# Perceiver layer, expert phase: reloads of the down-projection tails split between two DMA queues, round counts packed into two words for the tensor engine, and an early Silu on the scalar engine

A Trainium2 kernel in raw Bass, reviewed for correctness before it was run.

## The reference

~~~python
import numpy as np
import jax
import jax.numpy as jnp
def _softmax(x, axis=-1):
    return jax.nn.softmax(x, axis=axis)
def _gelu(x):
    return jax.nn.gelu(x, approximate=True)
def _silu(x):
    return jax.nn.silu(x)
def _sigmoid(x):
    return jax.nn.sigmoid(x)
def _layernorm(x, axis=-1, eps=1e-05):
    m = jnp.mean(x, axis=axis, keepdims=True)
    v = jnp.var(x, axis=axis, keepdims=True)
    return (x - m) / jnp.sqrt(v + eps)
def _scatter_add(tgt, idx, src, axis=0):
    return tgt.at[idx].add(src)
def _segment_sum(src, seg, n):
    return jax.ops.segment_sum(src, seg, n)
kernel_name = 'mk_perceiver_d1_seqx_r4_5efe26'
def setup_inputs(seed: int=0):
    np.random.seed(seed)
    _w = jnp.asarray
    def _rec_inputs():
        import jax
        import jax.numpy as jnp
        _rk = jax.random.key(seed)
        x = -0.000125 + 0.9999 * jax.random.normal(jax.random.fold_in(_rk, 1), (1, 256, 512), jnp.float32)
        _lenS = 256 - jax.random.randint(jax.random.fold_in(_rk, 7), (1,), 0, max(1, 256 // 4) + 1, jnp.int32)
        _lenS2 = 4096 - jax.random.randint(jax.random.fold_in(_rk, 8), (1,), 0, max(1, 4096 // 4) + 1, jnp.int32)
        _ctx_2048P = jax.random.normal(jax.random.fold_in(_rk, 11), (1, 16, 512), jnp.float32)
        _ctx_2048c = jax.random.dirichlet(jax.random.fold_in(_rk, 511), 0.3 * jnp.ones((16,), jnp.float32), (1, 4096))
        _ctx_2048t = jnp.einsum('bsk,bkd->bsd', _ctx_2048c, _ctx_2048P)
        _ctx_2048t = _ctx_2048t * jax.lax.rsqrt(jnp.mean(jnp.square(_ctx_2048t)) + 1e-12) * 0.953939
        ctx_2048 = -0.000514642 + 1.00011 * (_ctx_2048t + 0.3 * jax.random.normal(jax.random.fold_in(_rk, 611), (1, 4096, 512), jnp.float32))
        _validS = jnp.arange(256)[None, :] < _lenS[:, None]
        _validS2 = jnp.arange(4096)[None, :] < _lenS2[:, None]
        _causal = jnp.tril(jnp.ones((256, 256), dtype=bool))
        mask_BxS2_bk0 = jnp.logical_not(jnp.broadcast_to(_validS2[:, :], (1, 4096)))
        return (x, ctx_2048, mask_BxS2_bk0)
    x, ctx_2048, mask_BxS2_bk0 = _rec_inputs()
    def _L0_xattn_setup():
        import jax, jax.numpy as jnp
        import numpy as np
        key = jax.random.key(seed)
        k1, k2, k3 = jax.random.split(key, 3)
        B, S, D, M = (8, 512, 512, 128)
        hidden_states = jax.random.normal(k1, (B, S, D), dtype=jnp.float32)
        memory_tokens = jax.random.normal(k2, (B, M, D), dtype=jnp.float32)
        memory_mask = jax.random.randint(k3, (B, M), 0, 2).astype(jnp.bool_)
        return {'hidden_states': hidden_states, 'memory_tokens': memory_tokens, 'memory_mask': memory_mask}
    _L0_xattn_all = _L0_xattn_setup()
    _L0_xattn_in = {k: v for k, v in _L0_xattn_all.items() if k in ()}
    del _L0_xattn_all
    def _L0_attn_setup():
        import jax, jax.numpy as jnp
        import numpy as np
        NUM_HEADS = 16
        ROPE_BASE = 10000.0
        QK_GAIN_INIT = 12.0
        EPS = 1e-06
        ROPE_MASK = jnp.asarray(np.tile([1.0, 0.0], NUM_HEADS // 2), dtype=jnp.float32)
        def _rope_cos_sin(seqlen, head_dim, dtype):
            half = head_dim // 2
            inv_freq = ROPE_BASE ** (-jnp.arange(0, half, dtype=jnp.float32) / half)
            theta = jnp.arange(seqlen, dtype=jnp.float32)[:, None] * inv_freq[None, :]
            return (jnp.cos(theta).astype(dtype), jnp.sin(theta).astype(dtype))
        def _apply_rope(t, cos, sin):
            d2 = t.shape[-1] // 2
            t1, t2 = (t[..., :d2], t[..., d2:])
            c = cos[None, :, None, :]
            s = sin[None, :, None, :]
            return jnp.concatenate([t1 * c - t2 * s, t1 * s + t2 * c], axis=-1)
        def _unit_norm(t):
            return t * jax.lax.rsqrt(jnp.sum(t * t, axis=-1, keepdims=True) + EPS)
        key = jax.random.key(seed)
        k0, k1, k2 = jax.random.split(key, 3)
        B, S, Dm = (2, 512, 512)
        x = jax.random.normal(k0, (B, S, Dm), dtype=jnp.float32)
        w_qkv = jax.random.normal(k1, (Dm, 3 * Dm), dtype=jnp.float32) * Dm ** (-0.5)
        w_out = jax.random.normal(k2, (Dm, Dm), dtype=jnp.float32) * Dm ** (-0.5)
        q_gain = jnp.full((NUM_HEADS,), QK_GAIN_INIT, dtype=jnp.float32)
        return {'x': x, 'w_qkv': w_qkv, 'w_out': w_out, 'q_gain': q_gain}
    _L0_attn_all = _L0_attn_setup()
    _L0_attn_in = {k: v for k, v in _L0_attn_all.items() if k in ('w_qkv', 'w_out', 'q_gain')}
    del _L0_attn_all
    def _L0_ffn_setup():
        import jax, jax.numpy as jnp
        import numpy as np
        B, S, H, I, E, K = (2, 256, 512, 192, 64, 8)
        key = jax.random.key(seed)
        ks = jax.random.split(key, 5)
        lecun = lambda k, shape, fan_in: jax.random.normal(k, shape, jnp.float32) / np.sqrt(fan_in).astype(np.float32)
        return {'hidden_states': jax.random.normal(ks[0], (B, S, H), jnp.float32), 'gate_w': lecun(ks[1], (H, E), H), 'gate_proj_w': lecun(ks[2], (E, H, I), H), 'up_proj_w': lecun(ks[3], (E, H, I), H), 'down_proj_w': lecun(ks[4], (E, I, H), I)}
    _L0_ffn_all = _L0_ffn_setup()
    _L0_ffn_in = {k: v for k, v in _L0_ffn_all.items() if k in ('gate_w', 'gate_proj_w', 'up_proj_w', 'down_proj_w')}
    del _L0_ffn_all
    return {'x': x, 'ctx_2048': ctx_2048, 'mask_BxS2_bk0': mask_BxS2_bk0, 'L0_attn_w_qkv': _L0_attn_in['w_qkv'], 'L0_attn_w_out': _L0_attn_in['w_out'], 'L0_attn_q_gain': _L0_attn_in['q_gain'], 'L0_ffn_gate_w': _L0_ffn_in['gate_w'], 'L0_ffn_gate_proj_w': _L0_ffn_in['gate_proj_w'], 'L0_ffn_up_proj_w': _L0_ffn_in['up_proj_w'], 'L0_ffn_down_proj_w': _L0_ffn_in['down_proj_w']}
def reference(x, ctx_2048, mask_BxS2_bk0, L0_attn_w_qkv, L0_attn_w_out, L0_attn_q_gain, L0_ffn_gate_w, L0_ffn_gate_proj_w, L0_ffn_up_proj_w, L0_ffn_down_proj_w):
    import jax
    import jax.numpy as jnp
    def _L0_xattn_ref(hidden_states, memory_tokens, memory_mask):
        import jax, jax.numpy as jnp
        import numpy as np
        B, S, D = hidden_states.shape
        scale = 1.0 / jnp.sqrt(jnp.asarray(D, hidden_states.dtype))
        scores = jnp.einsum('bsd,bmd->bsm', hidden_states, memory_tokens) * scale
        neg_inf = jnp.asarray(-1e+30, scores.dtype)
        scores = jnp.where(memory_mask[:, None, :], scores, neg_inf)
        attn = jax.nn.softmax(scores, axis=-1)
        readout = jnp.einsum('bsm,bmd->bsd', attn, memory_tokens)
        valid_b = jnp.any(memory_mask, axis=-1)
        out = jnp.where(valid_b[:, None, None], readout, jnp.zeros_like(readout))
        return out
    def _L0_attn_ref(x, w_qkv, w_out, q_gain):
        import jax, jax.numpy as jnp
        import numpy as np
        NUM_HEADS = 16
        ROPE_BASE = 10000.0
        QK_GAIN_INIT = 12.0
        EPS = 1e-06
        ROPE_MASK = jnp.asarray(np.tile([1.0, 0.0], NUM_HEADS // 2), dtype=jnp.float32)
        def _rope_cos_sin(seqlen, head_dim, dtype):
            half = head_dim // 2
            inv_freq = ROPE_BASE ** (-jnp.arange(0, half, dtype=jnp.float32) / half)
            theta = jnp.arange(seqlen, dtype=jnp.float32)[:, None] * inv_freq[None, :]
            return (jnp.cos(theta).astype(dtype), jnp.sin(theta).astype(dtype))
        def _apply_rope(t, cos, sin):
            d2 = t.shape[-1] // 2
            t1, t2 = (t[..., :d2], t[..., d2:])
            c = cos[None, :, None, :]
            s = sin[None, :, None, :]
            return jnp.concatenate([t1 * c - t2 * s, t1 * s + t2 * c], axis=-1)
        def _unit_norm(t):
            return t * jax.lax.rsqrt(jnp.sum(t * t, axis=-1, keepdims=True) + EPS)
        B, S, Dm = x.shape
        H = NUM_HEADS
        D = Dm // H
        qkv = (x @ w_qkv).reshape(B, S, 3, H, D)
        q, k, v = (qkv[:, :, 0], qkv[:, :, 1], qkv[:, :, 2])
        q = _unit_norm(q)
        k = _unit_norm(k)
        cos, sin = _rope_cos_sin(S, D, x.dtype)
        m = ROPE_MASK[None, None, :, None]
        q = m * _apply_rope(q, cos, sin) + (1.0 - m) * q
        k = m * _apply_rope(k, cos, sin) + (1.0 - m) * k
        logits = jnp.einsum('bshd,bthd->bhst', q, k) * q_gain[None, :, None, None]
        causal = jnp.tril(jnp.ones((S, S), dtype=bool))
        logits = jnp.where(causal[None, None], logits, jnp.finfo(logits.dtype).min)
        attn = jax.nn.softmax(logits, axis=-1)
        y = jnp.einsum('bhst,bthd->bshd', attn, v).reshape(B, S, Dm)
        return y @ w_out
    def _L0_ffn_ref(hidden_states, gate_w, gate_proj_w, up_proj_w, down_proj_w):
        import jax, jax.numpy as jnp
        import numpy as np
        B, S, H, I, E, K = (2, 256, 512, 192, 64, 8)
        b, s, h = hidden_states.shape
        x = hidden_states.reshape(-1, h)
        router_logits = x @ gate_w
        routing_weights, selected = jax.lax.top_k(router_logits, K)
        routing_weights = jax.nn.softmax(routing_weights, axis=-1)
        flat_sel = selected.reshape(-1)
        order = jnp.argsort(flat_sel)
        hidden_sorted = jnp.repeat(x, K, axis=0)[order]
        group_sizes = jnp.zeros((E,), jnp.int32).at[flat_sel].add(1)
        gate = jax.lax.ragged_dot(hidden_sorted, gate_proj_w, group_sizes)
        up = jax.lax.ragged_dot(hidden_sorted, up_proj_w, group_sizes)
        down = jax.lax.ragged_dot(jax.nn.silu(gate) * up, down_proj_w, group_sizes)
        unsort = jnp.argsort(order)
        out = down[unsort].reshape(-1, K, h)
        out = jnp.sum(out * routing_weights[..., None], axis=1)
        return out.reshape(b, s, h)
    x = x + _L0_xattn_ref(_layernorm(x, axis=-1), ctx_2048, mask_BxS2_bk0)
    x = x + _L0_attn_ref(_layernorm(x, axis=-1), L0_attn_w_qkv, L0_attn_w_out, L0_attn_q_gain)
    x = x + _L0_ffn_ref(_layernorm(x, axis=-1), L0_ffn_gate_w, L0_ffn_gate_proj_w, L0_ffn_up_proj_w, L0_ffn_down_proj_w)
    return x
_drawn_inputs = setup_inputs
def setup_inputs(seed=0):
    import zlib
    import numpy as np
    out = dict(_drawn_inputs(seed))
    spreads = {'L0_attn_q_gain': (12.0, 0.2)}
    factors = {}
    for name, (base, spread) in spreads.items():
        noise = np.random.default_rng([zlib.crc32(name.encode()), seed]).standard_normal(out[name].shape)
        drawn = base * np.exp(spread * noise) if base else spread * noise
        out[name] = jnp.asarray(drawn.astype(out[name].dtype))
    for name, factor in factors.items():
        out[name] = (out[name] * factor).astype(out[name].dtype)
    return out
~~~

## The kernel before

This version passed the check below.

Parts that the change does not touch are left out, as marked.

~~~python
import numpy as np
import concourse.bass as bass
from concourse import mybir
from contextlib import ExitStack
F32 = mybir.dt.float32
BF16 = mybir.dt.bfloat16
F32R = mybir.dt.float32r
I32 = mybir.dt.int32
U8 = mybir.dt.uint8
ALU = mybir.AluOpType
ACT = mybir.ActivationFunctionType
AX = mybir.AxisListType
P = 128
TOK, D = 256, 512
TH = TOK // P
DC = D // P
MEM = 4096
GRP = 512
NG = MEM // GRP
KC = GRP // P
HEADS, HD = 16, 32
HG = 4
EXP_N, TOPK, INTER = 64, 8, 192
TEAM = 4
TEAMS = EXP_N // TEAM
BLK = P // TEAM
RING = 4
LAPS = TEAMS // RING
EARLY = 3
FIXED = EARLY * TEAM
LATE = TEAMS - EARLY
AHEAD = 20000
MAIN_I = P
TAIL_I = INTER - MAIN_I
EPS_LN, EPS_UNIT = 1e-5, 1e-6
XSCALE = float(1.0 / np.sqrt(np.float32(D)))
BIG = 1e30
LOWEST = -3.0e38
def perceiver(nc, x, ctxm, mask, w_qkv, w_out, q_gain, gate_w, gate_proj, up_proj, down_proj,
              rope_cs, out):
    es = ExitStack()
    with es:
        def sb(name, shape, dt=F32):
            return es.enter_context(nc.sbuf_tensor(name, shape, dt))
        def sem(name):
            return es.enter_context(nc.semaphore(name))
        psum = es.enter_context(nc.psum_tensor("psum", [P, 8, 512], F32))
        bank = [psum[:, i, :] for i in range(8)]
        ident = sb("ident", [P, P])
        ident_b = sb("ident_b", [P, P], BF16)
        causal_b = sb("causal_b", [P, 3, P], BF16)
        order_row = sb("order_row", [EXP_N, EXP_N])
        order_col = sb("order_col", [EXP_N, 1])
        turn_row = sb("turn_row", [EXP_N, EXP_N])
        slot_no = sb("slot_no", [P, TOK // BLK, BLK])
        ones_b = sb("ones_b", [P, P], BF16)
        ones_f = sb("ones_f", [P, HD])
        later_b = sb("later_b", [P, TH, TOK], BF16)
        col_i = sb("col_i", [P, 1])
        row8 = sb("row8", [NG, NG])
        x_sb = sb("x_sb", [P, TH, D])
        xn = sb("xn", [P, TH, D])
        xnT = sb("xnT", [P, DC, TOK])
        stats = sb("stats", [P, TH, 6])
        meanvar = sb("meanvar", [P, TH, 2])
        rstd = sb("rstd", [P, TH])
        var_eps = sb("var_eps", [P, TH])
# ... lines 68 to 77 left out
        before = sb("before", [NG, 1])
        plan = sb("plan", [1, 16], I32)
        any_valid = sb("any_valid", [P, 1])
        GU_W = DC * INTER
        DOWN_AT = 2 * GU_W
        TAIL_AT = DOWN_AT + D
        SLOT_W = TAIL_AT + D // 2
        TEAM_W = TEAM * SLOT_W
# ... lines 86 to 102 left out
        LAST = EARLY * TEAM_W
        END = RING * TEAM_W + 7168
# ... lines 105 to 160 left out
        a_scale = sb("a_scale", [P, TH])
        place_T = sb("place_T", [P, TOK], F32R)
        y_parts = sb("y_parts", [P, 2, D], F32R)
        w_slot = sb("w_slot", [P, 1])
# ... lines 165 to 168 left out
        head_r = sb("head_r", [P, TH, 2 * HEADS])
        head_t = sb("head_t", [P, TH, 2 * HEADS])
        q_neg = sb("q_neg", [P, TH, HEADS])
        s_max = sb("s_max", [P, 2, TH * 4])
        s_nmax = sb("s_nmax", [P, 2, TH * 4])
        logits = sb("logits", [P, TH, EXP_N])
        top8 = sb("top8", [P, TH, 8])
        cut = sb("cut", [P, TH, EXP_N])
        ntop = sb("ntop", [P, TH])
        rsum = sb("rsum", [P, TH])
        turns = sb("turns", [1, EXP_N], I32)
        cnt_i = sb("cnt_i", [1, TEAMS], I32)
        rounds = sb("rounds", [1, TEAMS], I32)
        s_x = sem("x_loaded")
        s_mask = sem("mask_loaded")
        s_const = sem("constants_ready")
        s_gpc = sem("gpsimd_chain")
        s_dve = sem("dve_chain")
        s_dvl = sem("dve_loop_chain")
        s_flag = sem("flags_ready")
        s_pos = sem("positions_ready")
        s_pick = sem("pick_ready")
        s_list = sem("list_in_psum")
        s_plan = sem("plan_ready")
        s_xn = sem("normed_ready")
# ... lines 194 to 236 left out
        s_x2 = sem("x2_ready")
        s_lg = sem("logits_in_psum")
        s_tv = sem("top_values_ready")
        s_ex = sem("router_exp_ready")
        s_ch = sem("chosen_ready")
        s_rw = sem("router_weights_ready")
        s_rank = sem("ranks_in_psum")
        s_num = sem("sizes_in_psum")
        s_flp = sem("tables_flipped_in_psum")
        s_flc = sem("tables_flipped")
        s_tnp = sem("tables_in_turn_order_in_psum")
        s_tn = sem("tables_in_turn_order")
        s_pk0 = sem("first_pick_written")
        s_xp1 = sem("first_parts_ready")
        s_xr1 = sem("first_rest_ready")
        s_xp2 = sem("second_parts_ready")
        s_xp = sem("third_parts_ready")
        s_trn = sem("turn_table_ready")
        s_lst = sem("turn_lists_in_psum")
        s_cnt = sem("turns_and_rounds_ready")
        s_rk = sem("rank_table_ready")
        s_ap = sem("rank_less_slot_ready")
        s_pk = sem("pick_written")
        s_mx = sem("mix_written")
        s_mtp = sem("mixT_in_psum")
        s_mt = sem("mixT_ready")
        s_xg = sem("gathered_in_psum")
        s_xgc = sem("gathered_ready")
        s_w = [sem(f"weights_loaded_{r}") for r in range(RING)]
        s_gu = sem("gate_up_in_psum")
        s_si = sem("silu_ready")
        s_h = sem("hidden_ready")
        s_htp = sem("hiddenT_in_psum")
        s_ht = sem("hiddenT_ready")
        s_y = sem("expert_out_in_psum")
        s_ws = sem("slot_weight_ready")
        s_yh = sem("weighted_out_first_part")
# ... lines 274 to 279 left out
        QK_BANKS = (6, 7, 0, 1)
        PT_BANKS = (6, 7, 0)
        class Chain:
            def __init__(self, eng, s, base=0):
                self.eng, self.s, self.base, self.n = eng, s, base, 0
            def step(self, ins, wait=True):
                self.n += 1
                ins.then_inc(self.s, 1)
                if wait:
                    self.wait()
            def wait(self):
                self.eng.wait_ge(self.s, self.base + self.n)
        ctx_rows = ctxm[0].rearrange("(g c p) d -> g p c d", g=NG, p=P)
        @block.sync
        def _(sp):
            sp.dma_start(mask_u8[:, :], mask[0].rearrange("(g n) -> g n", g=NG)).then_inc(s_mask, 16)
            sp.dma_start(x_sb[:, :, :], x[0].rearrange("(h p) d -> p h d", p=P)).then_inc(s_x, 16)
            sp.wait_ge(s_plan, 1)
            n = sp.value_load(plan[0:1, 15:16], min_val=1, max_val=NG // 2)
            with sp.Fori(0, n) as i:
                pair = [sp.value_load(plan[0:1, bass.ds(i * 2 + j, 1)], min_val=0, max_val=NG - 1) for j in range(2)]
                sp.wait_ge(s_o, 2 * i + 2)
                for j, g in enumerate(pair):
                    sp.dma_start(ctx[:, j], ctx_rows[g]).then_inc(s_ctx[j], 16)
            sp.dma_start(wqkv_sb, w_qkv.rearrange("(p c) n -> p c n", c=DC)).then_inc(s_wq, 16)
            sp.dma_start(wout_sb, w_out.rearrange("(c p) n -> p c n", c=DC)).then_inc(s_wo, 16)
            sp.dma_start(gate_sb[:, :, :], gate_w.rearrange("(p c) n -> p c n", c=DC)).then_inc(s_gw, 16)
            def team_of(q):
                return [sp.value_load(turns[0:1, bass.ds(q * TEAM + j, 1)], min_val=0, max_val=EXP_N - 1) for j in range(TEAM)]
            def load_team(team, r):
                for j, e in enumerate(team):
                    lane = ring[r][:, j]
                    for dst, src in ((lane[:, 0:GU_W], gate_proj[bass.ds(e, 1)].rearrange("e (p c) n -> p (e c n)", c=DC)),
                                     (lane[:, GU_W:DOWN_AT], up_proj[bass.ds(e, 1)].rearrange("e (p c) n -> p (e c n)", c=DC)),
                                     (lane[:, DOWN_AT:TAIL_AT], down_proj[bass.ds(e, 1), 0:MAIN_I].rearrange("e r n -> (e r) n")),
                                     (lane[0:TAIL_I, TAIL_AT:SLOT_W], down_proj[bass.ds(e, 1), MAIN_I:, 0:D // 2].rearrange("e r n -> (e r) n")),
                                     (lane[TAIL_I:, TAIL_AT:SLOT_W], down_proj[bass.ds(e, 1), MAIN_I:, D // 2:].rearrange("e r n -> (e r) n"))):
                        sp.dma_start(dst, src).then_inc(s_w[r], 16)
            for r in range(EARLY - 1):
                load_team(range(r * TEAM, (r + 1) * TEAM), r)
            sp.wait_ge(s_x1, 2)
            load_team(range((EARLY - 1) * TEAM, EARLY * TEAM), EARLY - 1)
            sp.wait_ge(s_op, 2)
            sp.wait_ge(s_cnt, 2)
            load_team(team_of(EARLY), EARLY)
            done = sp.alloc_register("sp_done")
            sp.reg_mov(done, 0)
            def reload(q, r):
                count = sp.value_load(rounds[0:1, bass.ds(q - RING, 1)], min_val=1, max_val=TOK // BLK)
                sp.reg_add(done, done, count)
                team = team_of(q)
                sp.wait_ge(s_y, sp.snap(done))
                load_team(team, r)
            with sp.Fori(1, LAPS) as lap:
                for r in range(RING):
                    reload(lap * RING + r, r)
            for h in range(TH):
                sp.wait_ge(s_fin, h + 1)
                sp.dma_start(out[0, h * P:(h + 1) * P, :], x_sb[:, h]).then_inc(s_out, 16)
            sp.wait_ge(s_out, 32)
        def inverse_root(dve, ch, y, v, t):
            yi, vi = y.bitcast(I32), v.bitcast(I32)
            ch.step(dve.tensor_scalar(yi, vi, 1, None, ALU.logical_shift_right))
            ch.step(dve.tensor_scalar(yi, yi, -1.0, float(0x5F3759DF), ALU.mult, ALU.add))
            for _ in range(3):
                ch.step(dve.tensor_tensor(t, y, y, ALU.mult))
                ch.step(dve.scalar_tensor_tensor(t, t, -0.5, v, ALU.mult, ALU.mult))
                ch.step(dve.scalar_tensor_tensor(y, t, 1.5, y, ALU.add, ALU.mult))
        def rotate(eng, ch, h, src, dst, parts):
            cos = cs_sb[:, h, 0, :].unsqueeze(1).to_broadcast([P, HEADS // 2, HD // 2])
            sin = cs_sb[:, h, 1, :].unsqueeze(1).to_broadcast([P, HEADS // 2, HD // 2])
            pairs, out = (t.rearrange("p (a d) -> p a d", d=2 * HD) for t in (src, dst))
            t1, t2 = pairs[:, :, 0:HD // 2], pairs[:, :, HD // 2:HD]
            bits = [parts[:, n].rearrange("p (a d) -> p a d", d=HD // 2) for n in range(4)]
            for bit, t, f in zip(bits, (t1, t2, t1, t2), (cos, sin, sin, cos)):
                ch.step(eng.tensor_tensor(bit, t, f, ALU.mult), wait=False)
            ch.wait()
            ch.step(eng.tensor_tensor(out[:, :, 0:HD // 2], bits[0], bits[1], ALU.subtract), wait=False)
            return eng.tensor_tensor(out[:, :, HD // 2:HD], bits[2], bits[3], ALU.add)
        def half_norm(dve, ch, h):
            v, u, z = var_eps[:, h:h + 1], root_t[:, h:h + 1], rstd[:, h:h + 1]
# ... lines 361 to 380 left out
        def _(pool):
            ch = Chain(pool, s_gpc)
            ch.step(pool.memset(ident[:, :], 0.0), wait=False)
            ch.step(pool.memset(ones_b[:, :], 1.0), wait=False)
            ch.step(pool.memset(ident_b[:, :], 0.0), wait=False)
            ch.step(pool.memset(causal_b[:, :, :], 0.0), wait=False)
            ch.step(pool.memset(later_b[:, :, :], 1.0), wait=True)
            pool.affine_select(out=ident[:, :], in_=ident[:, :], compare_op=ALU.not_equal, fill=1.0,
                               base=0, pattern=[[-1, P]], channel_multiplier=1).then_inc(s_const, 1)
            pool.affine_select(out=later_b[:, :, :], in_=later_b[:, :, :], compare_op=ALU.is_gt, fill=0.0,
                               base=0, pattern=[[-P, TH], [1, TOK]], channel_multiplier=-1).then_inc(s_const, 1)
            pool.iota(col_i[:, :], pattern=[[0, 1]], base=0, channel_multiplier=1,
                      allow_small_or_imprecise_dtypes=True).then_inc(s_const, 1)
# ... lines 394 to 435 left out
            pool.wait_ge(s_rw, 1)
            pool.wait_ge(s_cnt, 2)
            step = pool.alloc_register("pool_step")
            pool.reg_mov(step, 0)
            def rounds_of(q, table):
                count = pool.value_load(rounds[0:1, bass.ds(q, 1)], min_val=1, max_val=TOK // BLK)
                cols = bass.ds(q * TEAM, TEAM)
                def over_slots(t):
                    return t[:, :, cols].unsqueeze(3).to_broadcast([P, TH, TEAM, BLK])
                with pool.Fori(0, count) as r:
                    v = pool.snap(step)
                    slots = slot_no[:, bass.ds(r, 1), :].unsqueeze(1).to_broadcast([P, TH, TEAM, BLK])
                    pool.wait_ge(s_pk, v + 1)
                    pool.tensor_tensor(apart, over_slots(table[:, 1]), slots, ALU.subtract).then_inc(s_ap, 1)
                    pool.wait_ge(s_pk, v + 2)
                    pool.wait_ge(s_mtp, v + 1)
                    pool.tensor_tensor(mix_t, pick_t, over_slots(table[:, 0]), ALU.mult).then_inc(s_mx, 1)
                    pool.reg_add(step, step, 1)
            with pool.Fori(0, EARLY) as q:
                rounds_of(q, rw_rank)
            pool.wait_ge(s_tn, 1)
            with pool.Fori(EARLY, TEAMS) as q:
                rounds_of(q, turned)
            pool.wait_ge(s_pk, pool.snap(step) + 1)
            pool.tensor_tensor(apart, apart, apart, ALU.subtract).then_inc(s_ap, 1)
        @block.vector
        def _(dve):
            ch = Chain(dve, s_dve)
            dve.memset(place_T[:, :].bitcast(F32), 0.0).then_inc(s_mt, 1)
            dve.memset(y_parts[:, :, :].bitcast(F32), 0.0).then_inc(s_yl, 1)
            for h in range(TH):
                dve.memset(bank[4 + 2 * h], 0.0).then_inc(s_o, 1)
            ch.step(dve.memset(o_acc, 0.0), wait=False)
            ch.step(dve.memset(alpha[:, :], 0.0), wait=False)
            ch.step(dve.memset(l_run[:, :], 0.0), wait=False)
            ch.step(dve.memset(m_run[:, :], LOWEST), wait=False)
            dve.wait_ge(s_const, 4)
            ch.step(dve.tensor_copy(col_b[:, :], col_i[0:EXP_N, :]), wait=False)
            dve.wait_ge(s_mask, 16)
            dve.tensor_reduce(flag_b[:, :], mask_u8[:, :], AX.X, ALU.max).then_inc(s_flag, 1)
            dve.wait_ge(s_flag, 1)
            ch.step(dve.tensor_copy(flag[:, :], flag_b[:, :]), wait=False)
            ch.step(dve.tensor_scalar(bias8[:, :], mask_u8[:, :], 1.0, BIG, ALU.subtract, ALU.mult))
            dve.wait_ge(s_pos, 1)
            ch.step(dve.tensor_scalar(after[:, :], col_i[0:NG, :], bank[2][0:NG, 1:2], bank[2][0:NG, 0:1], ALU.add, ALU.subtract))
            ch.step(dve.tensor_scalar(before[:, :], bank[2][0:NG, 0:1], after[:, :], flag[:, :], ALU.subtract, ALU.mult))
            dve.tensor_scalar(pick_b[:, :], row8[:, :], after[:, :], before[:, :], ALU.subtract, ALU.is_equal).then_inc(s_pick, 1)
            ch.step(dve.tensor_scalar(pick[:, :], row8[:, :], after[:, :], before[:, :], ALU.subtract, ALU.is_equal), wait=False)
            ch.step(dve.tensor_scalar(any_valid[:, :], bank[2][:, 1:2], 1.0, None, ALU.min), wait=False)
            ch.step(dve.memset(plan[:, :], 0))
            half_n = plan[0:1, 15:16]
            ch.step(dve.tensor_scalar(half_n, bank[2][0:1, 1:2], 1.0, None, ALU.add))
            ch.step(dve.tensor_scalar(half_n, half_n, 1, None, ALU.arith_shift_right))
            ch.step(dve.tensor_scalar(half_n, half_n, 1.0, None, ALU.max))
# ... lines 490 to 498 left out
            STEPS = 13
            with dve.Fori(0, n) as i:
                lc = Chain(dve, s_dvl, base=i * STEPS)
                for h in range(TH):
                    dve.wait_ge(s_o, 2 * i + h + 1)
                    dve.scalar_tensor_tensor(o_acc[:, h], o_acc[:, h], alpha[:, h:h + 1], bank[4 + 2 * h],
                                             ALU.mult, ALU.add).then_inc(s_oc, 1)
                for j in range(2):
                    dve.tensor_scalar(bias_g[:, j], bias8[:, :], pick[:, bass.ds(2 * i + j, 1)], None,
# ... lines 508 to 512 left out
                def first_max(h):
                    hs = slice(h, h + 1)
                    dve.wait_ge(s_s, 4 * i + h + 1)
                    lc.step(dve.tensor_reduce(m_grp[:, 0, hs], bank[4 + 2 * h], AX.X, ALU.max))
                    lc.step(dve.tensor_tensor(m_low[:, hs], m_run[:, hs], m_grp[:, 0, hs], ALU.max), wait=False)
                def second_max(h):
                    hs = slice(h, h + 1)
# ... lines 520 to 535 left out
                dve.wait_ge(s_md, 2 * i + 2)
                lc.step(dve.tensor_copy(m_run[:, :], m_new[:, :]), wait=False)
                dve.wait_ge(s_al, 2 * i + 2)
                lc.step(dve.tensor_tensor(l_old[:, :], l_run[:, :], alpha[:, :], ALU.mult), wait=False)
                lc.step(dve.tensor_tensor(r_pair[:, :], r_sum[:, :, 0], r_sum[:, :, 1], ALU.add))
                lc.step(dve.tensor_tensor(l_run[:, :], l_old[:, :], r_pair[:, :], ALU.add))
# ... lines 542 to 545 left out
            for h in range(TH):
                ch.step(dve.scalar_tensor_tensor(x_sb[:, h], o_acc[:, h], a_scale[:, h:h + 1], x_sb[:, h],
                                                 ALU.mult, ALU.add), wait=False)
            ch.wait()
            for h in range(TH):
                dve.wait_ge(s_o, 2 * n + h + 1)
                dve.scalar_tensor_tensor(x_sb[:, h], bank[4 + 2 * h], o_scale[:, h:h + 1], x_sb[:, h],
                                         ALU.mult, ALU.add).then_inc(s_x1, 1)
                dve.wait_ge(s_x1, h + 1)
                half_norm(dve, ch, h)
# ... lines 556 to 558 left out
            for h in range(TH):
                dve.wait_ge(s_sq, 2 * h + 2)
                keys = qk_n[:, h, D:2 * D]
                ch.step(rotate(dve, ch, h, bank[3 * h + 1], keys, rotk), wait=False)
                ch.step(dve.tensor_reduce(head_ss[:, h], squares[:, h].rearrange("p (a d) -> p a d", d=HD), AX.X, ALU.add))
                ch.step(dve.tensor_scalar(head_ss[:, h], head_ss[:, h], EPS_UNIT, None, ALU.add))
# ... lines 565 to 572 left out
                last.then_inc(s_rotk, 1)
                ch.step(dve.tensor_scalar(q_neg[:, h], head_r[:, h, 0:HEADS], -1.0, None, ALU.mult), wait=False)
            for g in (1, 3):
                dve.wait_ge(s_qkp, g + 1)
                dve.tensor_copy(qkT[:, g, :], bank[QK_BANKS[g]]).then_inc(s_qkd, 1)
            def row_max(u):
# ... lines 579 to 581 left out
                dve.wait_ge(s_sc, u + 1)
                ch.step(dve.tensor_reduce(top[:, 1, heads], psum[:, banks, 0:2 * P], AX.X, ALU.max), wait=False)
                ch.step(dve.tensor_reduce(top[:, 0, heads], psum[:, banks, 2 * P:3 * P], AX.X, ALU.max))
                dve.tensor_tensor(s_nmax[:, b].rearrange("p (h r) -> p h r", h=TH)[:, :, heads], top[:, :, heads],
# ... lines 586 to 588 left out
            for g in range(HG):
# ... lines 590 to 598 left out
                ch.step(dve.reciprocal(y_inv, bank[1][:, TOK:2 * TOK]))
                dve.tensor_tensor(xnT[:, g, :], bank[1][:, 0:TOK], y_inv, ALU.mult).then_inc(s_yn, 1)
            for h in range(TH):
                dve.wait_ge(s_op, h + 1)
                dve.tensor_tensor(x_sb[:, h], x_sb[:, h], bank[4 + h], ALU.add).then_inc(s_x2, 1)
                dve.wait_ge(s_x2, h + 1)
                half_norm(dve, ch, h)
# ... lines 606 to 618 left out
            ch.step(dve.tensor_tensor(rexp, rexp, chosen_b, ALU.mult))
            ch.step(dve.tensor_reduce(rsum[:, :], rexp, AX.X, ALU.add))
            ch.step(dve.reciprocal(rsum[:, :], rsum[:, :]))
            dve.tensor_tensor(rw, rexp, rsum[:, :].unsqueeze(2).to_broadcast([P, TH, EXP_N]), ALU.mult).then_inc(s_rw, 1)
            dve.wait_ge(s_rank, 1)
            dve.scalar_tensor_tensor(rank, bank[2][:, 0:TH * EXP_N].rearrange("p (h e) -> p h e", h=TH), 1.0,
                                     chosen_b, ALU.add, ALU.mult).then_inc(s_rk, 1)
            dve.wait_ge(s_tables, 11)
            dve.wait_ge(s_rk, 1)
            dve.tensor_tensor(pick_0, rank[:, :, 0:TEAM].unsqueeze(3).to_broadcast([P, TH, TEAM, BLK]),
                              slot_no[:, 0:1, :].unsqueeze(1).to_broadcast([P, TH, TEAM, BLK]), ALU.is_equal).then_inc(s_pk0, 1)
            dve.wait_ge(s_num, 1)
            n_col, n_row = bank[3][0:EXP_N, 0:1], bank[3][0:EXP_N, EXP_N:2 * EXP_N]
            ch.step(dve.tensor_scalar(size_key[0:EXP_N], n_col, float(EXP_N), order_col[:, :], ALU.mult, ALU.add), wait=False)
            ch.step(dve.scalar_tensor_tensor(size_keys[0:EXP_N], n_row, float(EXP_N), order_row[:, :], ALU.mult, ALU.add), wait=False)
            ch.step(dve.tensor_copy(size[0:EXP_N], n_col))
            ch.step(dve.tensor_scalar(larger[0:EXP_N], size_keys[0:EXP_N], size_key[0:EXP_N], None, ALU.is_gt))
            ch.step(dve.tensor_reduce(place[0:EXP_N], larger[0:EXP_N], AX.X, ALU.add))
            dve.tensor_scalar(turn[0:EXP_N], turn_row[:, :], place[0:EXP_N], None, ALU.is_equal).then_inc(s_trn, 1)
            dve.wait_ge(s_lst, 1)
            lists = bank[1][0:1, 0:2 * EXP_N]
            ch.step(dve.tensor_reduce(cnt_i[:, :], lists[:, EXP_N:].rearrange("p (q e) -> p q e", e=TEAM), AX.X, ALU.max))
            ch.step(dve.tensor_scalar(cnt_i[:, :], cnt_i[:, :], float(BLK - 1), None, ALU.add))
            ch.step(dve.tensor_scalar(cnt_i[:, :], cnt_i[:, :], BLK.bit_length() - 1, None, ALU.arith_shift_right))
            dve.tensor_scalar(rounds[:, :], cnt_i[:, :], 1.0, None, ALU.max).then_inc(s_cnt, 1)
            dve.tensor_copy(turns[:, :], lists[:, 0:EXP_N]).then_inc(s_cnt, 1)
            def write_pick():
                dve.tensor_scalar(pick_t, apart, 0.0, None, ALU.is_equal).then_inc(s_pk, 1)
            dve.wait_ge(s_cnt, 2)
            dve.wait_ge(s_ap, 1)
            write_pick()
            step = dve.alloc_register("dve_step")
            dve.reg_mov(step, 0)
            with dve.Fori(0, TEAMS) as q:
                count = dve.value_load(rounds[0:1, bass.ds(q, 1)], min_val=1, max_val=TOK // BLK)
                with dve.Fori(0, count):
                    v = dve.snap(step)
                    dve.wait_ge(s_ap, v + 2)
                    dve.wait_ge(s_xg, v + 1)
                    dve.wait_ge(s_mx, v + 1)
                    write_pick()
                    dve.wait_ge(s_si, v + 1)
                    dve.tensor_tensor(hid[:, 0:MAIN_I], silu[:, 0:MAIN_I], bank[0][:, INTER:INTER + MAIN_I], ALU.mult)
                    dve.tensor_tensor(hid_tails, silu[:, MAIN_I:].unsqueeze(1).to_broadcast([P, 2, TAIL_I]),
                                      bank[0][:, INTER + MAIN_I:2 * INTER].unsqueeze(1).to_broadcast([P, 2, TAIL_I]),
                                      ALU.mult).then_inc(s_h, 1)
                    dve.wait_ge(s_htp, v + 1)
                    dve.tensor_copy(hidT, bank[1][:, 0:2 * P].rearrange("p (k s) -> p k s", k=2)).then_inc(s_ht, 1)
                    dve.wait_ge(s_mtp, v + 2)
                    dve.tensor_reduce(w_slot[:, :], bank[2][:, 0:TOK], AX.X, ALU.add).then_inc(s_ws, 1)
                    dve.wait_ge(s_y, v + 1)
                    dve.tensor_scalar(place_T[:, :], bank[2][:, 0:TOK], 0.0, None, ALU.not_equal).then_inc(s_mt, 1)
                    dve.wait_ge(s_yh, v + 1)
                    dve.scalar_tensor_tensor(y_parts[:, 1], y_whole, w_slot[:, :], y_parts[:, 0], ALU.mult, ALU.subtract).then_inc(s_yl, 1)
                    dve.reg_add(step, step, 1)
            for h in range(TH):
                dve.wait_ge(s_mm, h + 1)
                dve.tensor_tensor(x_sb[:, h], x_sb[:, h], bank[4 + h], ALU.add).then_inc(s_fin, 1)
        @block.scalar
        def _(act):
# ... lines 679 to 722 left out
            def self_exp(u):
# ... lines 724 to 728 left out
                for r in (2 * p, 2 * p + 1):
                    for half, cols in ((1, slice(0, 2 * P)), (0, slice(2 * P, 3 * P))):
                        act.activation(s_probs[:, b, r, cols], bank[2 + r][:, cols], ACT.Exp,
                                       bias=s_nmax[:, b, 4 * half + r:4 * half + r + 1],
                                       scale=head_r[:, half, 4 * g + r:4 * g + r + 1]).then_inc(s_e, 1)
            self_exp(0)
            self_exp(1)
# ... lines 736 to 754 left out
                act.activation(rexp[:, h], logits[:, h], ACT.Exp, bias=ntop[:, h:h + 1]).then_inc(s_ex, 1)
            def copy_gathered():
                act.activation(xs, bank[3].rearrange("p (c s) -> p c s", c=DC), ACT.Copy).then_inc(s_xgc, 1)
            act.wait_ge(s_flp, 1)
            act.activation(flipped[0:EXP_N], bank[7][0:EXP_N, :].rearrange("p (a h t) -> p a h t", a=2, h=TH), ACT.Copy).then_inc(s_flc, 1)
            act.wait_ge(s_xg, 1)
            copy_gathered()
            act.wait_ge(s_tnp, 1)
            act.activation(turned, bank[6][:, 0:4 * EXP_N].rearrange("p (a h e) -> p a h e", a=2, h=TH), ACT.Copy).then_inc(s_tn, 1)
            act.wait_ge(s_cnt, 2)
            step = act.alloc_register("act_step")
            act.reg_mov(step, 0)
            with act.Fori(0, TEAMS) as q:
                count = act.value_load(rounds[0:1, bass.ds(q, 1)], min_val=1, max_val=TOK // BLK)
                with act.Fori(0, count):
                    v = act.snap(step)
                    act.wait_ge(s_gu, v + 1)
                    act.activation(silu, bank[0][:, 0:INTER], ACT.Silu).then_inc(s_si, 1)
                    act.wait_ge(s_xg, v + 2)
                    copy_gathered()
                    act.wait_ge(s_y, v + 1)
                    act.wait_ge(s_ws, v + 1)
                    act.activation(y_parts[:, 0], y_whole, ACT.Copy, scale=w_slot[:, :]).then_inc(s_yh, 1)
                    act.reg_add(step, step, 1)
        @block.tensor
        def _(pe):
            pe.wait_ge(s_const, 4)
            pe.wait_ge(s_flag, 1)
            pe.matmul(bank[2][0:NG, 0:1], later_b[0:NG, 0, 0:NG], flag_b[:, :], start=True, stop=True)
            pe.matmul(bank[2][:, 1:2], ones_b[0:NG, :], flag_b[:, :], start=True, stop=True).then_inc(s_pos, 1)
            pe.wait_ge(s_pick, 1)
            pe.matmul(bank[3][0:1, 0:NG], col_b[0:NG, :], pick_b[:, :], start=True, stop=True).then_inc(s_list, 1)
            for h in range(TH):
                pe.wait_ge(s_xn, h + 1)
                transpose_half(pe, 5 + 2 * h, h)
            pe.wait_ge(s_plan, 1)
            n = pe.value_load(plan[0:1, 15:16], min_val=1, max_val=NG // 2)
            pe.wait_ge(s_xna, 1)
            with pe.Fori(0, n) as i:
                def transpose_ctx(j):
                    pe.wait_ge(s_ctx[j], 16 * (i + 1))
# ... lines 796 to 799 left out
                def scores(j, h):
                    b = bank[4 + 2 * h + j]
                    pe.matmul(b, ones_b[0:NG, :], bias_g[:, j], start=True, stop=False)
                    for c in range(DC):
                        if h == 0:
                            pe.wait_ge(s_td if c % 2 else s_ta, 4 * i + 2 * j + c // 2 + 1)
                        last = pe.matmul(b, xnT[:, c, h * P:(h + 1) * P], ctxT[:, j, c], start=False, stop=(c == DC - 1))
                    last.then_inc(s_s, 1)
                def transpose_probs(h, j):
# ... lines 809 to 930 left out
            for h in range(TH):
# ... lines 932 to 938 left out
                last.then_inc(s_lg, 1)
            def mix(start=False, stop=False):
                for h in range(TH):
                    for part in range(2):
# ... lines 943 to 954 left out
            last.then_inc(s_rank, 1)
            for dst, left, right in ((bank[3][0:EXP_N, EXP_N:2 * EXP_N], lambda h: ones_b[:, 0:EXP_N], lambda h: chosen_b[:, h]),
                                     (bank[3][0:EXP_N, 0:1], lambda h: chosen_b[:, h], lambda h: ones_b[:, 0:1])):
                for h in range(TH):
                    last = pe.matmul(dst, left(h), right(h), start=(h == 0), stop=(h == TH - 1))
            last.then_inc(s_num, 1)
            for a, ready in ((0, s_rw), (1, s_rk)):
# ... lines 962 to 971 left out
            pe.wait_ge(s_xp, 2)
            pe.wait_ge(s_pk0, 1)
            pe.wait_ge(s_trn, 1)
            gather(pick_0)
            pe.matmul(bank[1][0:1, 0:EXP_N], col_i[0:EXP_N, :], turn[0:EXP_N], start=True, stop=True)
            pe.matmul(bank[1][0:1, EXP_N:2 * EXP_N], size[0:EXP_N], turn[0:EXP_N], start=True, stop=True).then_inc(s_lst, 1)
            pe.wait_ge(s_flc, 1)
            for a in range(2):
                for h in range(TH):
                    at = (a * TH + h) * EXP_N
                    last = pe.matmul(bank[6][:, at:at + EXP_N], flipped[0:EXP_N, a, h], turn[0:EXP_N], start=True, stop=True)
            last.then_inc(s_tnp, 1)
            pe.wait_ge(s_cnt, 2)
            step = pe.alloc_register("pe_step")
            pe.reg_mov(step, 0)
            def team_rounds(q, r, loads):
                pe.wait_ge(s_w[r], 16 * 5 * TEAM * loads)
                count = pe.value_load(rounds[0:1, bass.ds(q, 1)], min_val=1, max_val=TOK // BLK)
                with pe.Fori(0, count):
                    v = pe.snap(step)
                    pe.wait_ge(s_xgc, v + 1)
                    for c in range(DC):
                        for e in range(TEAM):
                            quarter = slice(e * BLK, (e + 1) * BLK)
                            w = ring[r][:, e, 0:DOWN_AT].rearrange("p (g c n) -> p g c n", g=2, c=DC)
                            last = pe.matmul(bank[0][quarter, 0:2 * INTER], xs[:, c, quarter], w[:, :, c, :],
                                             start=(c == 0), stop=(c == DC - 1))
                    last.then_inc(s_gu, 1)
                    pe.wait_ge(s_pk, v + 3)
                    gather(pick_t)
# ... lines 1002 to 1011 left out
                    mix()
                    pe.wait_ge(s_ht, v + 1)
                    for k in range(2):
                        for half in range(2):
                            for e in range(TEAM):
                                quarter = slice(e * BLK, (e + 1) * BLK)
                                rows = slice(0, P) if k == 0 else slice(half * TAIL_I, (half + 1) * TAIL_I)
                                at = TAIL_AT if k else DOWN_AT + half * (D // 2)
                                last = pe.matmul(y_half[half][quarter, :], hidT[rows, k, quarter],
                                                 ring[r][rows, e, at:at + D // 2], start=(k == 0), stop=(k == 1))
                    last.then_inc(s_y, 1)
                    pe.reg_add(step, step, 1)
            with pe.Fori(0, LAPS) as lap:
                for r in range(RING):
                    team_rounds(lap * RING + r, r, lap + 1)
            pe.wait_ge(s_yl, pe.snap(step) + 1)
            pe.wait_ge(s_mt, pe.snap(step) + 1)
            mix(stop=True)
_INS = ['x', 'ctx_2048', 'mask_BxS2_bk0', 'L0_attn_w_qkv', 'L0_attn_w_out', 'L0_attn_q_gain', 'L0_ffn_gate_w',
        'L0_ffn_gate_proj_w', 'L0_ffn_up_proj_w', 'L0_ffn_down_proj_w']
def kernel(**inputs):
    import numpy as _np
    import concourse.bacc as _bacc
    from concourse import mybir as _mybir
    from concourse.bass_utils import run_bass_kernel_spmd as _run
    nc = _bacc.Bacc("TRN2", target_bir_lowering=False, num_devices=1)
    arrays, args = {}, []
    for name in _INS:
        a = _np.ascontiguousarray(inputs[name])
        arrays[f"in_{name}_dram"] = a
        args.append(nc.dram_tensor(f"in_{name}_dram", a.shape, _mybir.dt.from_np(a.dtype), kind="ExternalInput").ap())
    inv_freq = _np.float32(10000.0) ** (-_np.arange(HD // 2, dtype=_np.float32) / _np.float32(HD // 2))
    theta = _np.arange(TOK, dtype=_np.float32)[:, None] * inv_freq[None, :]
    arrays["rope_dram"] = _np.stack([_np.cos(theta), _np.sin(theta)], axis=1).astype(_np.float32)
    args.append(nc.dram_tensor("rope_dram", (TOK, 2, HD // 2), _mybir.dt.float32, kind="ExternalInput").ap())
    args.append(nc.dram_tensor("out_0_dram", (1, TOK, D), _mybir.dt.float32, kind="ExternalOutput").ap())
    perceiver(nc, *args)
    r = _run(nc, [arrays], core_ids=[0])
    return r.results[0]["out_0_dram"]
~~~

## The change

The change takes work off the sync queue and the tensor engine in the expert loop. Reloads of a ring slot leave the second half of each expert's down-projection tail to the scalar engine's DMA queue, which issues it between two teams' rounds. The sixteen round counts are packed as 3-bit digits into two int32 words, so the tensor engine loads two values once and shifts instead of loading a count per team. A one-element Silu before the loop brings in the activation table ahead of the first real use.

~~~diff
--- before.py
+++ after.py
@@ -51,8 +51,9 @@
         causal_b = sb("causal_b", [P, 3, P], BF16)
         order_row = sb("order_row", [EXP_N, EXP_N])
         order_col = sb("order_col", [EXP_N, 1])
         turn_row = sb("turn_row", [EXP_N, EXP_N])
+        warm = sb("warm", [1, 1])
         slot_no = sb("slot_no", [P, TOK // BLK, BLK])
         ones_b = sb("ones_b", [P, P], BF16)
         ones_f = sb("ones_f", [P, HD])
         later_b = sb("later_b", [P, TH, TOK], BF16)
@@ -177,8 +178,11 @@
         ntop = sb("ntop", [P, TH])
         rsum = sb("rsum", [P, TH])
         turns = sb("turns", [1, EXP_N], I32)
         cnt_i = sb("cnt_i", [1, TEAMS], I32)
+        radix = sb("radix", [1, TEAMS])
+        spare = sb("spare", [1, TEAMS])
+        packs = sb("packs", [1, 2], I32)
         rounds = sb("rounds", [1, TEAMS], I32)
         s_x = sem("x_loaded")
         s_mask = sem("mask_loaded")
         s_const = sem("constants_ready")
@@ -245,8 +249,9 @@
         s_flp = sem("tables_flipped_in_psum")
         s_flc = sem("tables_flipped")
         s_tnp = sem("tables_in_turn_order_in_psum")
         s_tn = sem("tables_in_turn_order")
+        s_warm = sem("silu_table_in")
         s_pk0 = sem("first_pick_written")
         s_xp1 = sem("first_parts_ready")
         s_xr1 = sem("first_rest_ready")
         s_xp2 = sem("second_parts_ready")
@@ -289,8 +294,12 @@
                     self.wait()
             def wait(self):
                 self.eng.wait_ge(self.s, self.base + self.n)
         ctx_rows = ctxm[0].rearrange("(g c p) d -> g p c d", g=NG, p=P)
+        def tail_of(lane, e, half):
+            cols = slice(half * (D // 2), (half + 1) * (D // 2))
+            return (lane[half * TAIL_I:(half + 1) * TAIL_I, TAIL_AT:SLOT_W],
+                    down_proj[bass.ds(e, 1), MAIN_I:, cols].rearrange("e r n -> (e r) n"))
         @block.sync
         def _(sp):
             sp.dma_start(mask_u8[:, :], mask[0].rearrange("(g n) -> g n", g=NG)).then_inc(s_mask, 16)
             sp.dma_start(x_sb[:, :, :], x[0].rearrange("(h p) d -> p h d", p=P)).then_inc(s_x, 16)
@@ -305,16 +314,15 @@
             sp.dma_start(wout_sb, w_out.rearrange("(c p) n -> p c n", c=DC)).then_inc(s_wo, 16)
             sp.dma_start(gate_sb[:, :, :], gate_w.rearrange("(p c) n -> p c n", c=DC)).then_inc(s_gw, 16)
             def team_of(q):
                 return [sp.value_load(turns[0:1, bass.ds(q * TEAM + j, 1)], min_val=0, max_val=EXP_N - 1) for j in range(TEAM)]
-            def load_team(team, r):
+            def load_team(team, r, tails=2):
                 for j, e in enumerate(team):
                     lane = ring[r][:, j]
-                    for dst, src in ((lane[:, 0:GU_W], gate_proj[bass.ds(e, 1)].rearrange("e (p c) n -> p (e c n)", c=DC)),
-                                     (lane[:, GU_W:DOWN_AT], up_proj[bass.ds(e, 1)].rearrange("e (p c) n -> p (e c n)", c=DC)),
-                                     (lane[:, DOWN_AT:TAIL_AT], down_proj[bass.ds(e, 1), 0:MAIN_I].rearrange("e r n -> (e r) n")),
-                                     (lane[0:TAIL_I, TAIL_AT:SLOT_W], down_proj[bass.ds(e, 1), MAIN_I:, 0:D // 2].rearrange("e r n -> (e r) n")),
-                                     (lane[TAIL_I:, TAIL_AT:SLOT_W], down_proj[bass.ds(e, 1), MAIN_I:, D // 2:].rearrange("e r n -> (e r) n"))):
+                    parts = [(lane[:, 0:GU_W], gate_proj[bass.ds(e, 1)].rearrange("e (p c) n -> p (e c n)", c=DC)),
+                             (lane[:, GU_W:DOWN_AT], up_proj[bass.ds(e, 1)].rearrange("e (p c) n -> p (e c n)", c=DC)),
+                             (lane[:, DOWN_AT:TAIL_AT], down_proj[bass.ds(e, 1), 0:MAIN_I].rearrange("e r n -> (e r) n"))]
+                    for dst, src in parts + [tail_of(lane, e, half) for half in range(tails)]:
                         sp.dma_start(dst, src).then_inc(s_w[r], 16)
             for r in range(EARLY - 1):
                 load_team(range(r * TEAM, (r + 1) * TEAM), r)
             sp.wait_ge(s_x1, 2)
@@ -328,9 +336,9 @@
                 count = sp.value_load(rounds[0:1, bass.ds(q - RING, 1)], min_val=1, max_val=TOK // BLK)
                 sp.reg_add(done, done, count)
                 team = team_of(q)
                 sp.wait_ge(s_y, sp.snap(done))
-                load_team(team, r)
+                load_team(team, r, tails=1)
             with sp.Fori(1, LAPS) as lap:
                 for r in range(RING):
                     reload(lap * RING + r, r)
             for h in range(TH):
@@ -460,8 +468,10 @@
             pool.tensor_tensor(apart, apart, apart, ALU.subtract).then_inc(s_ap, 1)
         @block.vector
         def _(dve):
             ch = Chain(dve, s_dve)
+            for q in range(TEAMS // 2):
+                ch.step(dve.memset(radix[:, q::TEAMS // 2], float(8 ** q)), wait=False)
             dve.memset(place_T[:, :].bitcast(F32), 0.0).then_inc(s_mt, 1)
             dve.memset(y_parts[:, :, :].bitcast(F32), 0.0).then_inc(s_yl, 1)
             for h in range(TH):
                 dve.memset(bank[4 + 2 * h], 0.0).then_inc(s_o, 1)
@@ -641,8 +651,12 @@
             ch.step(dve.tensor_scalar(cnt_i[:, :], cnt_i[:, :], float(BLK - 1), None, ALU.add))
             ch.step(dve.tensor_scalar(cnt_i[:, :], cnt_i[:, :], BLK.bit_length() - 1, None, ALU.arith_shift_right))
             dve.tensor_scalar(rounds[:, :], cnt_i[:, :], 1.0, None, ALU.max).then_inc(s_cnt, 1)
             dve.tensor_copy(turns[:, :], lists[:, 0:EXP_N]).then_inc(s_cnt, 1)
+            dve.wait_ge(s_cnt, 2)
+            ch.step(dve.scalar_tensor_tensor(spare[:, :], rounds[:, :], -1.0, radix[:, :], ALU.add, ALU.mult))
+            ch.step(dve.tensor_reduce(radix[:, 0:2], spare[:, :].rearrange("p (w q) -> p w q", w=2), AX.X, ALU.add))
+            dve.tensor_copy(packs[:, :], radix[:, 0:2]).then_inc(s_cnt, 1)
             def write_pick():
                 dve.tensor_scalar(pick_t, apart, 0.0, None, ALU.is_equal).then_inc(s_pk, 1)
             dve.wait_ge(s_cnt, 2)
             dve.wait_ge(s_ap, 1)
@@ -763,9 +777,10 @@
             act.activation(turned, bank[6][:, 0:4 * EXP_N].rearrange("p (a h e) -> p a h e", a=2, h=TH), ACT.Copy).then_inc(s_tn, 1)
             act.wait_ge(s_cnt, 2)
             step = act.alloc_register("act_step")
             act.reg_mov(step, 0)
-            with act.Fori(0, TEAMS) as q:
+            act.activation(warm[:, :], warm[:, :], ACT.Silu).then_inc(s_warm, 1)
+            def rounds_of(q):
                 count = act.value_load(rounds[0:1, bass.ds(q, 1)], min_val=1, max_val=TOK // BLK)
                 with act.Fori(0, count):
                     v = act.snap(step)
                     act.wait_ge(s_gu, v + 1)
@@ -775,8 +790,19 @@
                     act.wait_ge(s_y, v + 1)
                     act.wait_ge(s_ws, v + 1)
                     act.activation(y_parts[:, 0], y_whole, ACT.Copy, scale=w_slot[:, :]).then_inc(s_yh, 1)
                     act.reg_add(step, step, 1)
+            rounds_of(0)
+            with act.Fori(1, LAPS) as lap:
+                for r in range(RING):
+                    act.wait_ge(s_y, act.snap(step))
+                    for j in range(TEAM):
+                        e = act.value_load(turns[0:1, bass.ds((lap * RING + r) * TEAM + j, 1)], min_val=0, max_val=EXP_N - 1)
+                        dst, src = tail_of(ring[r][:, j], e, 1)
+                        act.dma_start(dst, src).then_inc(s_w[r], 16)
+                    rounds_of(lap * RING + r - EARLY)
+            with act.Fori(TEAMS - EARLY, TEAMS) as q:
+                rounds_of(q)
         @block.tensor
         def _(pe):
             pe.wait_ge(s_const, 4)
             pe.wait_ge(s_flag, 1)
@@ -980,14 +1006,16 @@
                 for h in range(TH):
                     at = (a * TH + h) * EXP_N
                     last = pe.matmul(bank[6][:, at:at + EXP_N], flipped[0:EXP_N, a, h], turn[0:EXP_N], start=True, stop=True)
             last.then_inc(s_tnp, 1)
-            pe.wait_ge(s_cnt, 2)
+            pe.wait_ge(s_cnt, 3)
+            word = [pe.value_load(packs[0:1, w:w + 1], min_val=0, max_val=8 ** (TEAMS // 2) - 1) for w in range(2)]
             step = pe.alloc_register("pe_step")
             pe.reg_mov(step, 0)
-            def team_rounds(q, r, loads):
+            left = pe.alloc_register("pe_counts_left")
+            def team_rounds(r, loads):
                 pe.wait_ge(s_w[r], 16 * 5 * TEAM * loads)
-                count = pe.value_load(rounds[0:1, bass.ds(q, 1)], min_val=1, max_val=TOK // BLK)
+                count = pe.snap((pe.snap(left) & 7) + 1, min_val=1, max_val=TOK // BLK)
                 with pe.Fori(0, count):
                     v = pe.snap(step)
                     pe.wait_ge(s_xgc, v + 1)
                     for c in range(DC):
@@ -1020,11 +1048,14 @@
                                 last = pe.matmul(y_half[half][quarter, :], hidT[rows, k, quarter],
                                                  ring[r][rows, e, at:at + D // 2], start=(k == 0), stop=(k == 1))
                     last.then_inc(s_y, 1)
                     pe.reg_add(step, step, 1)
-            with pe.Fori(0, LAPS) as lap:
-                for r in range(RING):
-                    team_rounds(lap * RING + r, r, lap + 1)
+                pe.reg_mov(left, pe.snap(left) >> 3)
+            for w in range(2):
+                pe.reg_mov(left, word[w])
+                with pe.Fori(w * LAPS // 2, (w + 1) * LAPS // 2) as lap:
+                    for r in range(RING):
+                        team_rounds(r, lap + 1)
             pe.wait_ge(s_yl, pe.snap(step) + 1)
             pe.wait_ge(s_mt, pe.snap(step) + 1)
             mix(stop=True)
 _INS = ['x', 'ctx_2048', 'mask_BxS2_bk0', 'L0_attn_w_qkv', 'L0_attn_w_out', 'L0_attn_q_gain', 'L0_ffn_gate_w',
~~~

## The check

The check is the build for the chip, then a run in the instruction-level simulator with its race detector on. The run must end, and the outputs must be finite and agree with the reference within bounds. The ways it can end:

A. it passes
B. a data race: two accesses to the same memory (SBUF, PSUM or DRAM) that nothing orders, a PSUM bank conflict among them
C. a semaphore race: a wait that different increments can meet, or an increment or clear that is not ordered with a wait and can change what the wait sees
D. deadlock or hang: instructions wait on each other for ever, whether the build finds the cycle, the simulator stops, or the run times out
E. NaN or inf turns up in an output or on the way
F. wrong values: finite, but they differ from the reference by more than the check allows
G. a read of memory that was never written or still holds another tile's data, or an access out of bounds
H. the build refuses the kernel: no space, an operand or instruction that the hardware rules do not allow, or a check of the builder such as low-precision accumulation
I. the chip stops the program with an error

## The review, before the run

**Ring weights, `s_w[r]`.**
- The first fill of each slot (teams 0 to 3) comes from SP with `tails=2`. That is 5 DMAs × 4 experts × 16 = 320.
- A reload is SP with `tails=1`, 4 × 4 × 16 = 256, plus ACT, 1 × 4 × 16 = 64. The total is again 320.
- PE waits on `16 * 5 * TEAM * loads`: 320, 640, 960, 1280. Each value needs every DMA of that lap from both queues.
- A later lap cannot add early, because both issuers first wait on `s_y`, which PE raises only after passing the previous `s_w[r]` wait.

**ACT overwriting a slot.**
- Before loading team q = `lap * RING + r`, ACT has run teams 0 to q−4: `rounds_of(0)`, then one team per step.
- `act.wait_ge(s_y, act.snap(step))` therefore covers team q−4, the former tenant of `ring[r]`. This orders both the PE reads and the earlier DMA writes.
- The two tail halves use partitions 0–63 and 64–127, so SP and ACT do not overlap.
- `turns` is covered on ACT by `act.wait_ge(s_cnt, 2)`.

**Trip counts and deadlock on ACT.**
- Teams run as 0, then 1..12 (`lap * RING + r - EARLY`), then 13..15, sixteen in all. The largest `turns` index is 63.
- The new `s_y` wait is already met by the last `act.wait_ge(s_y, v + 1)`, so it adds no cycle.
- ACT issues team q's tails before processing team q−3, while PE needs them only at team q.

**Packed counts.**
- `radix[:, q::TEAMS // 2]` puts 8^q at q and q+8, and the rearrange `(w q)` matches that.
- Rounds are 1..8, so digits are 0..7 and a word is at most 8^8 − 1 = 16777215. This is below 2^24 and exact in fp32.
- PE takes the low digit, adds 1, and shifts by 3 after the inner loop. Words 0 and 1 cover laps 0–1 and 2–3.
- `radix` memsets are covered by later `ch` waits. `spare`, the reduction into `radix[:, 0:2]` and the copy to `packs` are chained.

**`s_cnt`.** The third increment follows `dve.wait_ge(s_cnt, 2)`, so it cannot stand in for `rounds` or `turns`. PE waits for 3 before reading `packs`.

**Builder risk.** `pe.snap((pe.snap(left) & 7) + 1, min_val=..., max_val=...)` and `pe.reg_mov(left, pe.snap(left) >> 3)` use expression operators that the rest of the visible kernel does not. New SBUF is about 140 bytes a partition before padding, next to an arena of 44032 words if `END` counts fp32 words. One semaphore is added. None of these looks likely to be refused.

**`warm`: the place that deserves the least trust.**
- It is declared as `warm = sb("warm", [1, 1])`. The only other use in the change is `act.activation(warm[:, :], warm[:, :], ACT.Silu).then_inc(s_warm, 1)`.
- The name is new, so no omitted line of the old kernel can write it. There is no memset, DMA or copy into it.
- The instruction reads its own output buffer before anything has written it. `s_warm` has no waiter, and no wait could help, because there is no producer.
- The simulator holds NaN in never-written memory, so the operand is NaN and Silu(NaN) is stored back.
- Nothing consumes the result, so final outputs would be right. The kernel survives only if the simulator ignores a bad operand on a dead value.
- The instruction is unconditional and runs before any expert round on ACT. A memset of `warm` ordered by a semaphore, or a source that is already initialised, would close it.
- A check that reports the resulting NaN rather than the read would give E for the same cause.

Everything else traced closes.

Chances: A 0.25, B 0.03, C 0.03, D 0.02, E 0.21, F 0.02, G 0.37, H 0.06, I 0.01.

Forecast: G

## The result

The version read memory that it had not written, or went out of bounds.

~~~text
RuntimeError: Attempt to read data for sbuf tensor warm (id: 12) accessed memory that's uninitialized
~~~

## The repair

A later version passed the same check. Against the failing version:

~~~diff
--- before.py
+++ after.py
@@ -772,19 +772,19 @@
             act.wait_ge(s_flp, 1)
             act.activation(flipped[0:EXP_N], bank[7][0:EXP_N, :].rearrange("p (a h t) -> p a h t", a=2, h=TH), ACT.Copy).then_inc(s_flc, 1)
             act.wait_ge(s_xg, 1)
             copy_gathered()
             act.wait_ge(s_tnp, 1)
             act.activation(turned, bank[6][:, 0:4 * EXP_N].rearrange("p (a h e) -> p a h e", a=2, h=TH), ACT.Copy).then_inc(s_tn, 1)
             act.wait_ge(s_cnt, 2)
             step = act.alloc_register("act_step")
             act.reg_mov(step, 0)
-            act.activation(warm[:, :], warm[:, :], ACT.Silu).then_inc(s_warm, 1)
+            act.activation(warm[:, :], ntop[0:1, 0:1], ACT.Silu).then_inc(s_warm, 1)
             def rounds_of(q):
                 count = act.value_load(rounds[0:1, bass.ds(q, 1)], min_val=1, max_val=TOK // BLK)
                 with act.Fori(0, count):
                     v = act.snap(step)
                     act.wait_ge(s_gu, v + 1)
                     act.activation(silu, bank[0][:, 0:INTER], ACT.Silu).then_inc(s_si, 1)
                     act.wait_ge(s_xg, v + 2)
                     copy_gathered()
                     act.wait_ge(s_y, v + 1)
@@ -1007,22 +1007,22 @@
                     at = (a * TH + h) * EXP_N
                     last = pe.matmul(bank[6][:, at:at + EXP_N], flipped[0:EXP_N, a, h], turn[0:EXP_N], start=True, stop=True)
             last.then_inc(s_tnp, 1)
             pe.wait_ge(s_cnt, 3)
             word = [pe.value_load(packs[0:1, w:w + 1], min_val=0, max_val=8 ** (TEAMS // 2) - 1) for w in range(2)]
             step = pe.alloc_register("pe_step")
             pe.reg_mov(step, 0)
             left = pe.alloc_register("pe_counts_left")
             def team_rounds(r, loads):
-                pe.wait_ge(s_w[r], 16 * 5 * TEAM * loads)
                 count = pe.snap((pe.snap(left) & 7) + 1, min_val=1, max_val=TOK // BLK)
                 with pe.Fori(0, count):
                     v = pe.snap(step)
+                    pe.wait_ge(s_w[r], 16 * 5 * TEAM * loads)
                     pe.wait_ge(s_xgc, v + 1)
                     for c in range(DC):
                         for e in range(TEAM):
                             quarter = slice(e * BLK, (e + 1) * BLK)
                             w = ring[r][:, e, 0:DOWN_AT].rearrange("p (g c n) -> p g c n", g=2, c=DC)
                             last = pe.matmul(bank[0][quarter, 0:2 * INTER], xs[:, c, quarter], w[:, :, c, :],
                                              start=(c == 0), stop=(c == DC - 1))
                     last.then_inc(s_gu, 1)
                     pe.wait_ge(s_pk, v + 3)
~~~

## Which parts matter

Each of these was run through the same check:

- only the part of the repair at lines 781 to 781 (from `act.activation(warm[:, :], warm[:, :], ACT.Silu).then_inc(s_warm, 1)`) of the failing version: passed the check
- only the part of the repair at lines 1016 to 1016 (from `pe.wait_ge(s_w[r], 16 * 5 * TEAM * loads)`) of the failing version: read memory that it had not written, or went out of bounds, as before
- only the part of the repair at lines 1020 to 1020 (from `pe.wait_ge(s_xgc, v + 1)`) of the failing version: read memory that it had not written, or went out of bounds, as before

## Why

**The fault.** The change adds a buffer, `warm = sb("warm", [1, 1])`, and one instruction that uses it: `act.activation(warm[:, :], warm[:, :], ACT.Silu).then_inc(s_warm, 1)`. Source and destination are the same single element. Nothing in the change writes `warm` beforehand, whether by memset, copy or DMA. The name is new with this change, so no unchanged line of the old kernel writes it either.

**How the message comes about.** The scalar engine passes `act.wait_ge(s_cnt, 2)`, sets its step register to 0 and reaches the activation. An activation reads its input in order to produce its output, so the read of `warm` comes before the first write to `warm`, which is this instruction's own result. The tool names exactly that buffer: "Attempt to read data for sbuf tensor warm (id: 12) accessed memory that's uninitialized". The instruction stands outside every loop and under no condition, so every run meets it.

A wait could not have helped, because there is no producer to wait for. `s_warm` is incremented and no line shown waits on it.

**Which part of the repair removes it.** The new line is `act.activation(warm[:, :], ntop[0:1, 0:1], ACT.Silu).then_inc(s_warm, 1)`. Now `warm` is only a destination. The source is one element of `ntop`, which the scalar engine has already used as the bias of the router's exponential: `act.activation(rexp[:, h], logits[:, h], ACT.Exp, bias=ntop[:, h:h + 1]).then_inc(s_ex, 1)`. That instruction stands earlier in the same engine's stream, so `ntop` is written by then. The lines that write and order it are left out, but the passing run supports this.

This part alone, at line 781, passed the check. It is a cure and not a silencing: the instruction no longer reads unwritten bytes. Its purpose is kept, since it is still a Silu on the scalar engine ahead of the first real one.

**Which parts have nothing to do with it.** The repair also moves `pe.wait_ge(s_w[r], 16 * 5 * TEAM * loads)` from before the tensor engine's inner loop to inside it. Each half of that move, run alone, still ended as a read of memory not written.

The counts show why the old place was sound. A first fill is 5 DMAs × 4 experts × 16 = 320. A reload is 256 from the sync queue plus 64 from the scalar queue, also 320. The thresholds are 320, 640, 960 and 1280. Every team has at least one round, so the wait inside the loop still runs for each team, and in later rounds of a team it is already met.

**What the evidence does not settle.** The full message of the two partial runs that failed is not printed, only their kind. In both, the faulty Silu is still present, which is enough to explain them. The part that only deletes the outer wait would also leave the gate and up matmuls with no wait on the ring weights in the lines shown. What that would do with the Silu repaired is not run. Whether the early Silu saves any time is not shown.

## On a chip

Probably only the checker objects: the chip would read whatever bytes lie in that SBUF element, and the result goes back into `warm`, which no later line shown reads. The Trainium skill's page "ScalarE: Activation LUTs" says that special inputs such as NaN give per-function constants, and it names no fault for such an operand. This rests on that page and on the code shown having no later reader of `warm`; it was not run on a chip.

## The review in hindsight

The review named the instruction, the cause and the letter. The step that decided it was to look for a producer: "The name is new, so no omitted line of the old kernel can write it. There is no memset, DMA or copy into it." It also noted that no wait could help.

One of its two suggested cures, "a source that is already initialised", is the repair that passed. Its finding that the rest closes is borne out too: with only the Silu line repaired, the split tail loads, the `s_w[r]` totals and the packed counts all passed unchanged.

The real flaw is in weight, not in tracing. The review let the matter hang on whether "the simulator ignores a bad operand on a dead value", and described NaN flowing through Silu and being stored back. The tool stopped at the read itself, so whether the value was dead never came into it. Only 0.37 went to G, with 0.21 on E and 0.25 on a pass, although the trace had left no doubt that the read was of unwritten memory.

## What to carry to other kernels

When a change adds a dummy or warm-up instruction, check its inputs as strictly as those of real work: find the earlier instruction that writes each source. An instruction that uses the same new buffer as source and destination reads it first, so it needs a writer before it. That nothing uses the result does not excuse the read, and a semaphore on the instruction does not help. Here, taking an already written operand as the source removed the failure, as the run with only that line changed shows; check also that such an operand's write is ordered before the new read.
